# A change to a kernel

A Trainium2 kernel in raw Bass. Each change is traced through the code before it is run; then its result is given, and at the end why.

## The inputs

The reference program's inputs, by name, type and shape:

~~~text
x: float32 [2, 1024, 2048]
ctx_4096: float32 [2, 2048, 2048]
L0_xattn_x1_scale: float32 [1]
L0_xattn_x1_zp: float32 [1]
L0_xattn_x2_scale: float32 [1]
L0_xattn_x2_zp: float32 [1]
L0_ffn_weight: float32 [2048, 2048]
L0_ffn_bias: float32 [2048]
L0_ffn_centroids: float32 [64, 2048]
L0_ffn_assignments: int32 [2048]
~~~

## The kernel

This version passes the check below. Parts that the changes do not touch are left out, as marked.

~~~python
from contextlib import ExitStack
import concourse.bass as bass
from concourse import mybir
ALU = mybir.AluOpType
ACT = mybir.ActivationFunctionType
AX = mybir.AxisListType
F32 = mybir.dt.float32
F16 = mybir.dt.float16
BF16 = mybir.dt.bfloat16
U8 = mybir.dt.uint8
I32 = mybir.dt.int32
P = 128
EPS = 1e-5
TEMPERATURE = 0.1
THRESHOLD = 0.01
ROUND = 1.5 * 2.0 ** 23
ZMAX = 1792.0
XN_SCALE = 1024.0
SPLIT_TOP = 2.0 ** 14
def bass_xattn_ffn(nc, x, xT, ctx_t, params, w_t, cent_t, bias_t, assign_b, out_t):
    M, D = x.shape
    B, NT, HALVES, _, KH, _ = ctx_t.shape
    NK = HALVES * KH
    MB = M // B
    C = cent_t.shape[2]
    G = 512
    MT = MB // P
    OT = w_t.shape[0]
    GB, GA = MB // G, M // G
    T_ALL = B * NT
    assert B == 2 and NK * P == D and NT * P == D and OT == NT and MT == 8 and GB == 2
    y_dram = nc.dram_tensor("y_spill", (NT, P, M), F32, kind="Internal").ap()
    with ExitStack() as ctx:
        def sb(name, shape, dt):
            return ctx.enter_context(nc.sbuf_tensor(name, shape, dt))
        def sem(name):
            return ctx.enter_context(nc.semaphore(name))
        XY = sb("XY", [P, NT, M], F32)
        XYh = XY[:, :, :].rearrange("p n m -> p (n m)").bitcast(F16).rearrange("p (n m) -> p n m", n=NT)
        R0 = sb("R0", [P, 2 * NK * MB], U8)
        RX = sb("RX", [P, 2 * D * 4], U8)
        xu8 = sb("xu8", [P, D], U8)
        xq = sb("xq", [P, D], F16)
        RC = sb("RC", [P, 2, KH * P * 4], U8)
        cu8 = sb("cu8", [P, 2, KH * P], U8)
        RQ = sb("RQ", [P, 2 * NK * P * 2], U8)
        acc0 = sb("acc0", [P, MB], F32)
        ident = sb("ident", [P, P], F16)
        onesN = sb("onesN", [P, P], F32)
        ones16 = sb("ones16", [P, P], F16)
        par = sb("par", [P, 4], F32)
        cst = sb("cst", [P, 16], F32)
        flag = sb("flag", [P, 1], I32)
        dparts = sb("dparts", [P, 2, 3], BF16)
        dres = sb("dres", [P, 2], F32)
        bnst = sb("bnst", [P, 2, 4, 6], F32)
        mv = sb("mv", [P, 2, 2], F32)
        vst = sb("vst", [P, 2, 6], F32)
        bias_sb = sb("bias_sb", [P, OT], F32)
        wst = sb("wst", [P, 3, 8], F32)
        wbits = sb("wbits", [P, 3, 1], I32)
        rsel = sb("rsel", [P, 2, OT], F32)
        osc = sb("osc", [P, 2, 1], F32)
        ctx_f = [RC[:, h, :].bitcast(F32).rearrange("p (k n) -> p k n", k=KH) for h in range(2)]
        cu = [cu8[:, h, :].rearrange("p (k n) -> p k n", k=KH) for h in range(2)]
        q2 = RQ[:, :].bitcast(F16).rearrange("p (s k n) -> p s k n", s=2, k=NK)
        q1T1 = R0[:, :].bitcast(F16).rearrange("p (k m) -> p k m", k=NK)
        xs = RX[:, :].bitcast(F32).rearrange("p (s d) -> p s d", s=2)
        def q1T(b, k):
            if b == 1:
                return q1T1[:, k, :]
            n, h = NT // 2 + k // 2, k % 2
            return XYh[:, n, 2 * MB + h * MB:2 * MB + (h + 1) * MB]
        lnv = RX[:, :].bitcast(F32).rearrange("p (s m) -> p s m", s=4)
        MR, TT, acc1 = lnv[:, 0, :], [lnv[:, 1, :], lnv[:, 2, :]], lnv[:, 3, :]
        accs = [acc0[:, :], acc1]
        w_f = [RC[:, :, :].rearrange("p s n -> p (s n)").bitcast(F32), R0[:, 0:4 * D].bitcast(F32)]
        w_hi = [R0[:, 4 * D + 4 * D * s:4 * D + 4 * D * s + 2 * D].bitcast(F16).rearrange("p (k o) -> p k o", k=NK)
                for s in range(2)]
        w_lo = [R0[:, 6 * D + 4 * D * s:6 * D + 4 * D * s + 2 * D].bitcast(F16).rearrange("p (k o) -> p k o", k=NK)
                for s in range(2)]
        r0_rest = 12 * D
        c_hi = R0[:, r0_rest:r0_rest + 2 * NK * C].bitcast(F16)
        c_lo = R0[:, r0_rest + 2 * NK * C:r0_rest + 4 * NK * C].bitcast(F16)
        onehot = R0[0:C, r0_rest + 4 * NK * C:r0_rest + 4 * NK * C + 2 * D].bitcast(F16)
        c_f = RQ[:, 0:4 * NK * C].bitcast(F32)
        q_bc = RQ[:, 4 * NK * C:4 * NK * C + 2 * M].bitcast(F16)
        yt = xs
        soft = cu8[:, :, :].rearrange("p s n -> p (s n)").bitcast(F32)
        asg_i = xq[0:C, 0:2 * G].bitcast(I32)
        asg_f, asg_n = acc0[0:C, 0:G], acc0[0:C, G:2 * G]
        t_out = [acc0[:, 0:G], acc0[:, G:2 * G]]
        diag = xq[:, :].rearrange("p (t m) -> p t m", m=P)
        sst = sb("sst", [P, 3, MT], F32)
        qsel = sb("qsel", [P, B * MT], F32)
        hmax = sb("hmax", [P, B, C], F16)
        hall = sb("hall", [P, C], F16)
        csel = sb("csel", [C, 1], F16)
        cidx = sb("cidx", [C, 1], F32)
        cidx_i = sb("cidx_i", [C, 1], I32)
        ps = [ctx.enter_context(nc.psum_tensor(f"ps{i}", [P, G], F32)) for i in range(8)]
        ps_t = [ps[4 + h][:, :].bitcast(F16).rearrange("p (k m) -> p k m", m=P) for h in range(2)]
        (x_in0, x_in1, c_in0, c_in1, par_in, xt_in0, xt_in1, misc_in, asg_in, cent_in, w_in0, w_in1, y_in0, y_in1,
         spilled0, spilled1, stored0, stored1) = [sem(n) for n in (
            "x_in0 x_in1 c_in0 c_in1 par_in xt_in0 xt_in1 misc_in asg_in cent_in w_in0 w_in1 y_in0 y_in1 "
            "spilled0 spilled1 stored0 stored1").split()]
        x_in, c_in, w_in, y_in, stored = [x_in0, x_in1], [c_in0, c_in1], [w_in0, w_in1], [y_in0, y_in1], [stored0, stored1]
        xt_in, spilled = [xt_in0, xt_in1], [spilled0, spilled1]
        consts, const_step, const_ready = [sem(n) for n in "consts const_step const_ready".split()]
        stat_step, var_ready, root_ready, rstd_step, norm_ready, u8_ready, xq_ready, tp_ready, q1_ready = [
            sem(n) for n in "stat_step var_ready root_ready rstd_step norm_ready u8_ready xq_ready tp_ready q1_ready".split()]
        cu8_ready, q2_ready, attn_ready, y_ready, acc_ready = [
            sem(n) for n in "cu8_ready q2_ready attn_ready y_ready acc_ready".split()]
# ... lines 114 to 129 left out
        def place(o, g):
            if isinstance(o, int) and o < 2:
                return 1 + 2 * o + g if g < GB else 3 + 2 * o + g
            return GA * o + g + 1
        INV_S1, INV_S2, S12, NZI1, NZI2, D1, D2, SCRATCH = range(8)
        def wait(eng, s, value):
            if not (isinstance(value, int) and value <= 0):
                eng.wait_ge(s, value)
        def apart(eng, value):
            if not isinstance(value, int):
                eng.sem_inc(waited)
        def col(n):
            return cst[:, n:n + 1]
        block = ctx.enter_context(nc.Block())
        @block.sync
        def _(sp):
            def load_x(t, s):
                wait(sp, u8_ready, t - 1)
                sp.dma_start(xs[:, s, :], x[bass.ts(t, P), :]).then_inc(x_in[s], 16)
            def load_ctx(T):
                for h in range(2):
                    wait(sp, cu8_ready, 2 * T - 1 + h)
                    sp.dma_start(ctx_f[h], ctx_all[T, h]).then_inc(c_in[h], 16)
            ctx_all = ctx_t.rearrange("b n h p k m -> (b n) h p k m")
            xT_v = xT.rearrange("(n p) m -> n p m", p=P)
            def load_xT(b, n, s):
                sp.dma_start(XY[:, n, b * MB:(b + 1) * MB], xT_v[n, :, b * MB:(b + 1) * MB]).then_inc(xt_in[s], 16)
            def spill_y(b, n, s):
                wait(sp, y_ready, (b * NT + n + 1) * GB)
                sp.dma_start(y_dram[n, :, b * MB:(b + 1) * MB], XY[:, n, b * MB:(b + 1) * MB]).then_inc(spilled[s], 16)
            sp.dma_start(par[:, :], params).then_inc(par_in, 16)
            load_x(0, 0)
            load_x(1, 1)
            load_ctx(0)
            load_xT(0, 0, 0)
            load_x(2, 0)
            load_x(3, 1)
            with sp.Fori(2, MT // 2) as j:
                for s in range(2):
                    load_x(2 * j + s, s)
            load_x(MT, 0)
            sp.dma_start(bias_sb[:, :], bias_t).then_inc(misc_in, 16)
            def feed0(i, s, last=False):
                for p in range(2):
                    n = 2 * i + p
                    load_ctx(n + 1)
                    if p == 0 and not last:
                        load_x(MT + i + 1, 1 - s)
                    if not (last and p == 1):
                        load_xT(0, n + 1, 1 - p)
                    spill_y(0, n, p)
            with sp.Fori(0, MT // 2 - 1) as j:
                for s in range(2):
                    feed0(2 * j + s, s)
            feed0(MT - 2, 0)
            feed0(MT - 1, 1, last=True)
            wait(sp, attn_ready, NT * GB)
            load_xT(1, 0, 0)
            def feed1(n, p):
                load_ctx(NT + n + 1)
                load_xT(1, n + 1, 1 - p)
                spill_y(1, n, p)
            with sp.Fori(0, NT // 2 - 1) as i:
                for p in range(2):
                    feed1(2 * i + p, p)
            feed1(NT - 2, 0)
            wait(sp, cu8_ready, 2 * T_ALL)
            sp.dma_start(w_f[0], w_t[0]).then_inc(w_in[0], 16)
            spill_y(1, NT - 1, 1)
            wait(sp, attn_ready, T_ALL * GB)
            sp.dma_start(c_f, cent_t.rearrange("p k c -> p (k c)")).then_inc(cent_in, 16)
            sp.dma_start(w_f[1], w_t[1]).then_inc(w_in[1], 16)
            def load_w(o, s):
                wait(sp, wlo_ready, o - 1)
                sp.dma_start(w_f[s], w_t[o]).then_inc(w_in[s], 16)
            def load_y(o, s):
                sp.dma_start(yt[:, s, :], y_dram[o]).then_inc(y_in[s], 16)
            def store(o, s):
                wait(sp, final_step, 2 * GA * (o + 1))
                sp.dma_start(out_t[o], yt[:, s, :]).then_inc(stored[s], 16)
            wait(sp, lo_ready, T_ALL)
            for s in range(2):
                wait(sp, spilled[s], 16 * T_ALL // 2)
            load_y(0, 0)
            load_y(1, 1)
            load_w(2, 0)
            load_w(3, 1)
            for s in range(2):
                store(s, s)
                wait(sp, stored[s], 16)
                load_y(2 + s, s)
            with sp.Fori(1, OT // 2 - 1) as j:
                for s in range(2):
                    o = 2 * j + s
# ... lines 224 to 228 left out
            for g in range(GA):
                wait(sp, final_step, 2 * (GA * (OT - 1) + g + 1))
                sp.dma_start(out_t[OT - 1, :, g * G:(g + 1) * G], yt[:, 1, g * G:(g + 1) * G]).then_inc(stored[1], 16)
            wait(sp, stored[0], 16 * (OT // 2))
            wait(sp, stored[1], 16 * (OT // 2 - 1 + GA))
        @block.gpsimd
        def _(pool):
            pool.memset(ident[:, :], 0.0).then_inc(consts, 1)
            pool.wait_ge(consts, 1)
            pool.affine_select(out=ident[:, :], in_=ident[:, :], compare_op=ALU.not_equal, fill=1.0,
                               base=0, pattern=[[-1, P]], channel_multiplier=1).then_inc(consts, 1)
            pool.memset(onesN[:, :], 1.0 / D).then_inc(consts, 1)
            pool.memset(ones16[:, :], 1.0).then_inc(consts, 1)
            pool.iota(cidx_i[:, :], pattern=[[0, 1]], base=0, channel_multiplier=1).then_inc(consts, 1)
            pool.wait_ge(consts, 5)
            pool.tensor_copy(cidx[:, :], cidx_i[:, :]).then_inc(consts, 1)
            def over_partitions(o, s):
                wait(pool, wmax_ready, o + 1)
                apart(pool, o)
                pool.partition_all_reduce(wst[:, s, 1:2], wst[:, s, 0:1], P, bass.bass_isa.ReduceOp.max).then_inc(wall_ready, 1)
            over_partitions(0, 0)
            pool.wait_ge(cmax_ready, 1)
            pool.partition_all_reduce(wst[:, 2, 1:2], wst[:, 2, 0:1], P, bass.bass_isa.ReduceOp.max).then_inc(call_ready, 1)
            over_partitions(1, 1)
            pool.wait_ge(consts, 6)
            pool.wait_ge(attn_ready, T_ALL * GB)
            pool.wait_ge(varp_ready, GB)
            for h in range(D // G):
                part = slice(h * G, (h + 1) * G)
                pool.dma_start(asg_i, assign_b[:, part]).then_inc(asg_in, 16)
                pool.wait_ge(asg_in, 16 * (h + 1))
                pool.tensor_copy(asg_f, asg_i).then_inc(onehot_step, 1)
                pool.wait_ge(onehot_step, 5 * h + 1)
                pool.tensor_scalar(asg_n, asg_f, 0.0, float(C), ALU.is_lt, ALU.mult).then_inc(onehot_step, 1)
                pool.wait_ge(onehot_step, 5 * h + 2)
                pool.tensor_tensor(asg_f, asg_f, asg_n, ALU.add).then_inc(onehot_step, 1)
                pool.wait_ge(onehot_step, 5 * h + 3)
                pool.tensor_scalar(asg_f, asg_f, 0.0, float(C - 1), ALU.max, ALU.min).then_inc(onehot_step, 1)
                pool.wait_ge(onehot_step, 5 * h + 4)
                pool.tensor_scalar(onehot[:, part], asg_f, cidx[:, 0:1], None, ALU.is_equal).then_inc(onehot_step, 1)
                pool.wait_ge(onehot_step, 5 * h + 5)
            with pool.Fori(1, OT // 2) as j:
                for s in range(2):
                    over_partitions(2 * j + s, s)
        @block.scalar
        def _(act):
            def root(t, s):
                wait(act, var_ready, t + 1)
                act.activation(vst[:, s, 1:2], vst[:, s, 0:1], ACT.Sqrt).then_inc(root_ready, 1)
            def to_u8(t, s):
                wait(act, norm_ready, t + 1)
                wait(act, xq_ready, t)
                act.activation(xu8[:, :], xs[:, s, :], ACT.Identity, bias=par[:, 1:2]).then_inc(u8_ready, 1)
            def place_q1T(b, t, m):
                for h in range(2):
                    wait(act, tp_ready, 2 * t + h + 1)
                    apart(act, m)
                    if b == 0:
                        dst = XYh[:, NT // 2 + 4 * h:NT // 2 + 4 * h + 4, 2 * MB:4 * MB].rearrange(
                            "p n (h m) -> p n h m", h=2)[:, :, :, bass.ts(m, P)]
                        src = ps_t[h].rearrange("p (n h) m -> p n h m", h=2)
                    else:
                        dst, src = q1T1[:, 8 * h:8 * h + 8, bass.ts(m, P)], ps_t[h]
                    act.activation(dst, src, ACT.Copy).then_inc(q1_ready, 1)
            def dequant_ctx(T, p):
                for h in range(2):
                    wait(act, cu8_ready, 2 * T + h + 1)
                    if h == 0:
                        wait(act, attn_ready, (T - 1) * GB)
                    act.activation(q2[:, p, KH * h:KH * (h + 1), :], cu[h], ACT.Identity, bias=col(NZI2)).then_inc(q2_ready, 1)
            def square(b, j, s):
                wait(act, xc_ready, b * NT + j + 1)
                wait(act, accv_ready, b * NT + j - 1)
                apart(act, j)
                act.activation(TT[s], XY[:, j, b * MB:(b + 1) * MB], ACT.Square).then_inc(sq_ready, 1)
            def high(b, j, s):
                wait(act, xn_ready, b * NT + j + 1)
                apart(act, j)
                act.activation(XYh[:, j, 2 * b * MB:(2 * b + 1) * MB], TT[s], ACT.Copy).then_inc(hi_ready, 1)
            def mean_rows(b):
                for g in range(GB):
                    wait(act, mean_ready, GB * b + g + 1)
                    act.activation(MR[:, g * G:(g + 1) * G], ps[4 + g][:, :], ACT.Copy).then_inc(mu_ready, 1)
            def std_rows(b):
                wait(act, vt_ready, b + 1)
                act.activation(TT[0], MR, ACT.Sqrt).then_inc(vroot_ready, 1)
# ... lines 315 to 319 left out
            def rows(t, s):
                root(t + 1, 1 - s)
                to_u8(t, s)
                place_q1T(0, t - 1, t - 1)
            rows(1, 1)
            with act.Fori(1, MT // 2) as j:
                for s in range(2):
                    rows(2 * j + s, s)
            def step0(i, s, last=False):
                if not last:
                    root(MT + i + 1, 1 - s)
                to_u8(MT + i, s)
                if isinstance(i, int) and i == 0:
                    place_q1T(0, MT - 1, MT - 1)
                else:
                    place_q1T(1, MT + i - 1, i - 1)
                dequant_ctx(2 * i + 1, 1)
                dequant_ctx(2 * i + 2, 0)
            for s in range(2):
                step0(s, s)
            with act.Fori(1, MT // 2 - 1) as j:
                for s in range(2):
                    step0(2 * j + s, s)
            step0(MT - 2, 0)
            step0(MT - 1, 1, last=True)
            place_q1T(1, 2 * MT - 1, MT - 1)
            mean_rows(0)
            def square0(i):
                for p in range(2):
                    dequant_ctx(NT + 2 * i + p + 1, 1 - p)
                    for s in range(2):
                        square(0, 4 * i + 2 * p + s, s)
            square0(0)
            with act.Fori(1, NT // 4) as i:
                square0(i)
            std_rows(0)
            with act.Fori(0, NT // 4 - 1) as i:
                for p in range(2):
                    dequant_ctx(NT + NT // 2 + 2 * i + p + 1, 1 - p)
                    for s in range(2):
                        high(0, 4 * i + 2 * p + s, s)
            dequant_ctx(T_ALL - 1, 1)
            for s in range(4):
                high(0, NT - 4 + s, s % 2)
            def high_w(o, s):
                wait(act, wscale_ready, o + 1)
                if isinstance(o, int) and o < 2:
                    act.wait_ge(attn_ready, T_ALL * GB)
                elif isinstance(o, int) and o < 4:
                    act.wait_ge(dense_ready, place(o - 2, GA - 1))
                else:
                    act.wait_ge(dense_ready, GA * (o - 1))
                act.activation(w_hi[s].rearrange("p k o -> p (k o)"), w_f[s], ACT.Identity,
                               scale=wst[:, s, 4:5]).then_inc(whi_ready, 1)
            mean_rows(1)
            high_w(0, 0)
            act.wait_ge(cscale_step, 4)
            act.activation(c_hi, c_f, ACT.Identity, scale=wst[:, 2, 4:5]).then_inc(chi_ready, 1)
            for j in range(6):
                square(1, j, j % 2)
            high_w(1, 1)
            with act.Fori(3, NT // 2) as i:
                for s in range(2):
                    square(1, 2 * i + s, s)
# ... lines 384 to 387 left out
            for b in range(B):
                act.wait_ge(shift_ready, b + 1)
                act.activation(soft, soft, ACT.Exp, scale=wst[:, 2, 6:7]).then_inc(exp_ready, 1)
            for r in range(GA):
                act.wait_ge(qb_ready, r + 1)
                act.activation(q_bc[:, r * G:(r + 1) * G], ps[7 - r % 2][:, :], ACT.Copy).then_inc(qbc_ready, 1)
            def mask_rows(o, s):
                wait(act, osc_ready, o + 1)
                for g in range(GA):
                    act.wait_ge(dense_ready, place(o, g))
                    wait(act, final_step, 2 * (GA * o + g) - 2)
                    apart(act, o)
                    act.activation(t_out[g % 2], ps[banks[s][g]][:, :], ACT.Identity, scale=osc[:, s, :],
                                   bias=bcol(o)).then_inc(masked_ready, 1)
            def bcol(o):
                return rsel[:, 1, o:o + 1] if isinstance(o, int) else rsel[:, 1, bass.ds(o, 1)]
# ... lines 404 to 414 left out
        def _(dve):
            steps = [0]
            def link(ins):
                steps[0] += 1
                ins.then_inc(const_step, 1)
                dve.wait_ge(const_step, steps[0])
            dve.wait_ge(par_in, 16)
            for a, (s, z, inv, nzi, d) in enumerate(((0, 1, INV_S1, NZI1, D1), (2, 3, INV_S2, NZI2, D2))):
                link(dve.reciprocal(col(inv), par[:, s:s + 1]))
                link(dve.tensor_scalar(col(nzi), par[:, z:z + 1], ZMAX, -ZMAX, ALU.min, ALU.max))
                link(dve.tensor_scalar(col(nzi), col(nzi), ROUND, None, ALU.add))
                link(dve.tensor_scalar(col(nzi), col(nzi), ROUND, -1.0, ALU.subtract, ALU.mult))
                link(dve.scalar_tensor_tensor(out=col(d), in0=col(nzi), scalar=-1.0, in1=par[:, z:z + 1],
                                              op0=ALU.mult, op1=ALU.subtract))
                link(dve.tensor_copy(dres[:, a:a + 1], col(d)))
                for part in range(3):
                    link(dve.tensor_copy(dparts[:, a, part:part + 1], dres[:, a:a + 1]))
                    link(dve.tensor_tensor(dres[:, a:a + 1], dres[:, a:a + 1], dparts[:, a, part:part + 1], ALU.subtract))
            link(dve.tensor_tensor(col(S12), par[:, 0:1], par[:, 2:3], ALU.mult))
            link(dve.tensor_scalar(col(SCRATCH), col(D1), 0.0, None, ALU.not_equal))
            link(dve.tensor_scalar(col(SCRATCH + 1), col(D2), 0.0, None, ALU.not_equal))
            dve.tensor_tensor(flag[:, :], col(SCRATCH), col(SCRATCH + 1), ALU.add).then_inc(const_ready, 1)
            def stats(t, s):
                dve.wait_ge(x_in[s], 16 * (t // 2 + 1))
                for c in range(4):
                    last = dve.bn_stats(bnst[:, s, c, :], xs[:, s, c * 512:(c + 1) * 512])
                last.then_inc(stat_step, 1)
                dve.wait_ge(stat_step, 2 * t + 1)
                apart(dve, t)
                dve.bn_aggr(mv[:, s, :], bnst[:, s, :, :].rearrange("p a b -> p (a b)")).then_inc(stat_step, 1)
                dve.wait_ge(stat_step, 2 * t + 2)
                dve.tensor_scalar(vst[:, s, 0:1], mv[:, s, 1:2], EPS, None, ALU.add).then_inc(var_ready, 1)
            def normalise(t, s):
                v, r, y, a = [vst[:, s, n:n + 1] for n in range(4)]
                dve.wait_ge(root_ready, t + 1)
                dve.reciprocal(y, r).then_inc(rstd_step, 1)
                dve.wait_ge(rstd_step, 4 * t + 1)
                dve.scalar_tensor_tensor(out=a, in0=y, scalar=v, in1=y, op0=ALU.mult, op1=ALU.mult).then_inc(rstd_step, 1)
                dve.wait_ge(rstd_step, 4 * t + 2)
                dve.tensor_scalar(a, a, -0.5, 1.5, ALU.mult, ALU.add).then_inc(rstd_step, 1)
                dve.wait_ge(rstd_step, 4 * t + 3)
                dve.scalar_tensor_tensor(out=a, in0=a, scalar=y, in1=col(INV_S1), op0=ALU.mult, op1=ALU.mult).then_inc(rstd_step, 1)
                dve.wait_ge(rstd_step, 4 * t + 4)
                dve.tensor_scalar(xs[:, s, :], xs[:, s, :], mv[:, s, 0:1], a, ALU.subtract, ALU.mult).then_inc(norm_ready, 1)
            def to_f16(t):
                dve.wait_ge(u8_ready, t + 1)
                wait(dve, tp_ready, 2 * t)
                dve.tensor_scalar(xq[:, :], xu8[:, :], col(NZI1), None, ALU.add).then_inc(xq_ready, 1)
            def quant_ctx(T):
                for h in range(2):
                    dve.wait_ge(c_in[h], 16 * (T + 1))
                    wait(dve, q2_ready, 2 * T - 1 + h)
                    dve.tensor_scalar(cu[h], ctx_f[h], col(INV_S2), par[:, 3:4], ALU.mult, ALU.add).then_inc(cu8_ready, 1)
            def add_attention(b, n, p):
                for g in range(GB):
                    dve.wait_ge(attn_ready, GB * (b * NT + n) + g + 1)
                    if g == 0:
                        dve.wait_ge(xt_in[p], 8 * (b * NT + n - p) + 16)
                    yv = XY[:, n, b * MB + g * G:b * MB + (g + 1) * G]
                    dve.scalar_tensor_tensor(out=yv, in0=ps[2 * p + g][:, :], scalar=col(S12), in1=yv,
                                             op0=ALU.mult, op1=ALU.add).then_inc(y_ready, 1)
            def add_sum(b, n):
                dve.wait_ge(y_ready, GB * (b * NT + n + 1))
                yv = XY[:, n, b * MB:(b + 1) * MB]
                if isinstance(n, int) and n == 0:
                    dve.tensor_copy(accs[b], yv).then_inc(acc_ready, 1)
                else:
                    dve.wait_ge(acc_ready, b * NT + n)
                    dve.tensor_tensor(accs[b], accs[b], yv, ALU.add).then_inc(acc_ready, 1)
            def centre(b, j, s):
                dve.wait_ge(spilled[s], 8 * (b * NT + j - s) + 16)
                v = XY[:, j, b * MB:(b + 1) * MB]
                dve.tensor_tensor(v, v, MR, ALU.subtract).then_inc(xc_ready, 1)
            def add_square(b, j, s):
                dve.wait_ge(sq_ready, b * NT + j + 1)
                if isinstance(j, int) and j == 0:
                    dve.tensor_copy(accs[b], TT[s]).then_inc(accv_ready, 1)
                else:
                    dve.wait_ge(accv_ready, b * NT + j)
                    dve.tensor_tensor(accs[b], accs[b], TT[s], ALU.add).then_inc(accv_ready, 1)
            def inverse_std(b):
                base = 4 * b
                for g in range(GB):
                    dve.wait_ge(varp_ready, GB * b + g + 1)
                    last = dve.tensor_scalar(MR[:, g * G:(g + 1) * G], ps[4 + g][:, :], EPS, None, ALU.add)
                last.then_inc(vt_ready, 1)
                dve.wait_ge(vroot_ready, b + 1)
                dve.reciprocal(TT[0], TT[0]).then_inc(r_step, 1)
                dve.wait_ge(r_step, base + 1)
                dve.tensor_tensor(TT[1], TT[0], TT[0], ALU.mult).then_inc(r_step, 1)
                dve.wait_ge(r_step, base + 2)
                dve.scalar_tensor_tensor(out=MR, in0=TT[1], scalar=-0.5, in1=MR, op0=ALU.mult, op1=ALU.mult).then_inc(r_step, 1)
                dve.wait_ge(r_step, base + 3)
                dve.scalar_tensor_tensor(out=MR, in0=MR, scalar=1.5, in1=TT[0], op0=ALU.add, op1=ALU.mult).then_inc(r_step, 1)
                dve.wait_ge(r_step, base + 4)
            def scale_rows(b, j, s):
                wait(dve, hi_ready, b * NT + j - 1)
                wait(dve, lo_ready, b * NT + j - 1)
                dve.scalar_tensor_tensor(out=TT[s], in0=XY[:, j, b * MB:(b + 1) * MB], scalar=XN_SCALE, in1=MR,
                                         op0=ALU.mult, op1=ALU.mult).then_inc(xn_ready, 1)
            def low(b, j, s):
                dve.wait_ge(hi_ready, b * NT + j + 1)
                dve.tensor_tensor(XYh[:, j, (2 * b + 1) * MB:(2 * b + 2) * MB], TT[s],
                                  XYh[:, j, 2 * b * MB:(2 * b + 1) * MB], ALU.subtract).then_inc(lo_ready, 1)
            stats(0, 0)
            stats(1, 1)
            normalise(0, 0)
            quant_ctx(0)
            def rows(t, s):
                stats(t + 1, 1 - s)
                to_f16(t - 1)
                normalise(t, s)
            rows(1, 1)
            with dve.Fori(1, MT // 2) as j:
                for s in range(2):
                    rows(2 * j + s, s)
            def step0(i, s, last=False):
                if not last:
                    stats(MT + i + 1, 1 - s)
                to_f16(MT + i - 1)
                normalise(MT + i, s)
                for p in range(2):
                    n = 2 * i + p
                    quant_ctx(n + 1)
                    add_attention(0, n, p)
                    add_sum(0, n)
            for s in range(2):
                step0(s, s)
            with dve.Fori(1, MT // 2 - 1) as j:
                for s in range(2):
                    step0(2 * j + s, s)
            step0(MT - 2, 0)
            step0(MT - 1, 1, last=True)
            to_f16(2 * MT - 1)
            dve.wait_ge(mu_ready, GB)
            def half1(i, j, part):
                for p in range(2):
                    n = 2 * i + p
                    if not (isinstance(n, int) and n == NT - 1):
                        quant_ctx(NT + n + 1)
                    for s in range(2):
                        part(2 * j + p, s)
                    add_attention(1, n, p)
                    add_sum(1, n)
            def centre_part(jj, s):
                j = 2 * jj + s
                centre(0, j, s)
                if isinstance(j, int) and j == 0:
                    return
                add_square(0, j - 1, 1 - s)
            def scale_part(jj, s):
                j = 2 * jj + s
                scale_rows(0, j, s)
                if isinstance(j, int) and j == 0:
                    return
                low(0, j - 1, 1 - s)
            half1(0, 0, centre_part)
            with dve.Fori(1, NT // 4) as i:
                half1(i, i, centre_part)
            add_square(0, NT - 1, 1)
            inverse_std(0)
            half1(NT // 4, 0, scale_part)
            with dve.Fori(1, NT // 4 - 1) as i:
                half1(NT // 4 + i, i, scale_part)
            half1(NT // 2 - 1, NT // 4 - 1, scale_part)
            low(0, NT - 1, 1)
            def scale_chain(slot, from_sem, count, step, base):
                big, e, inv_e, sc, inv = [wst[:, slot, n:n + 1] for n in (1, 2, 3, 4, 5)]
                dve.wait_ge(from_sem, count)
                dve.tensor_scalar(big, big, 2.0 ** -100, None, ALU.max).then_inc(step, 1)
                dve.wait_ge(step, base + 1)
                dve.tensor_scalar(wbits[:, slot, :], big.bitcast(I32), 0x7F800000, None, ALU.bitwise_and).then_inc(step, 1)
                dve.wait_ge(step, base + 2)
                e = wbits[:, slot, :].bitcast(F32)
                dve.reciprocal(inv_e, e).then_inc(step, 1)
                dve.wait_ge(step, base + 3)
                dve.tensor_scalar(inv, e, 1.0 / SPLIT_TOP / XN_SCALE, None, ALU.mult)
                return inv_e, sc
            def scale_w(o, s):
                inv_e, sc = scale_chain(s, wall_ready, o + 1, wscale_step, 3 * o)
                dve.tensor_scalar(sc, inv_e, SPLIT_TOP, None, ALU.mult).then_inc(wscale_ready, 1)
            def max_w(o, s):
                dve.wait_ge(w_in[s], 16 * (o // 2 + 1))
                dve.tensor_reduce(wst[:, s, 0:1], w_f[s], AX.X, ALU.max, apply_absolute_value=True).then_inc(wmax_ready, 1)
            def low_w(o, s):
                dve.wait_ge(whi_ready, o + 1)
                dve.scalar_tensor_tensor(out=w_lo[s].rearrange("p k o -> p (k o)"), in0=w_f[s], scalar=wst[:, s, 4:5],
                                         in1=w_hi[s].rearrange("p k o -> p (k o)"), op0=ALU.mult, op1=ALU.subtract)\
                   .then_inc(wlo_ready, 1)
            def centre1(i):
                for s in range(2):
                    j = 2 * i + s
                    centre(1, j, s)
                    if not (isinstance(j, int) and j == 0):
                        add_square(1, j - 1, 1 - s)
            def scale1(i):
                for s in range(2):
                    j = 2 * i + s
                    scale_rows(1, j, s)
                    if not (isinstance(j, int) and j == 0):
                        low(1, j - 1, 1 - s)
# ... lines 616 to 619 left out
            inv_e, sc = scale_chain(2, call_ready, 1, cscale_step, 0)
            dve.tensor_scalar(sc, inv_e, SPLIT_TOP, None, ALU.mult).then_inc(cscale_step, 1)
            dve.wait_ge(cscale_step, 4)
            dve.tensor_scalar(wst[:, 2, 6:7], wst[:, 2, 5:6], 1.0 / TEMPERATURE, None, ALU.mult).then_inc(clo_ready, 1)
            low_w(0, 0)
            dve.wait_ge(chi_ready, 1)
            dve.scalar_tensor_tensor(out=c_lo, in0=c_f, scalar=sc, in1=c_hi, op0=ALU.mult, op1=ALU.subtract).then_inc(clo_ready, 1)
            dve.wait_ge(mu_ready, 2 * GB)
            centre1(0)
            centre1(1)
# ... lines 630 to 643 left out
            def wide(v):
                return v.unsqueeze(2).to_broadcast([P, MT, C])
            def slink(ins, count=[0]):
                count[0] += 1
                ins.then_inc(soft_step, 1)
                dve.wait_ge(soft_step, count[0])
            for b in range(B):
                lg = ps[6 + b][:, :].rearrange("p (t c) -> p t c", c=C)
                dve.wait_ge(logit_ready, b + 1)
                slink(dve.tensor_reduce(mx, lg, AX.X, ALU.max))
                dve.tensor_tensor(sv, lg, wide(mx), ALU.subtract).then_inc(shift_ready, 1)
                dve.wait_ge(exp_ready, b + 1)
                slink(dve.tensor_reduce(sm, sv, AX.X, ALU.add))
# ... lines 657 to 663 left out
            for t in range(B * MT):
                last = dve.tensor_scalar(diag[:, t, :], ident[:, :], qsel[:, t:t + 1], None, ALU.mult)
            last.then_inc(diag_ready, 1)
            dve.wait_ge(count_ready, 1)
            dve.tensor_scalar(csel[:, :], ps[6][0:C, 0:1], 0.0, None, ALU.is_gt).then_inc(csel_ready, 1)
# ... lines 669 to 671 left out
            dve.wait_ge(rsel_ready, 1)
            dve.tensor_tensor(rsel[:, 1, :], rsel[:, 0, :], bias_sb[:, :], ALU.mult).then_inc(rsel_ready, 1)
            dve.wait_ge(rsel_ready, 2)
            dve.wait_ge(qbc_ready, GA)
            def out_scale(o, s):
                wait(dve, masked_ready, GA * (o - 1))
                dve.wait_ge(wscale_ready, o + 1)
                r = rsel[:, 0, o:o + 1] if isinstance(o, int) else rsel[:, 0, bass.ds(o, 1)]
                dve.tensor_tensor(osc[:, s, :], wst[:, s, 5:6], r, ALU.mult).then_inc(osc_ready, 1)
            def finish(o, s):
                dve.wait_ge(y_in[s], 16 * (o // 2 + 1))
                for g in range(GA):
                    n = GA * o + g
                    dve.wait_ge(masked_ready, n + 1)
                    dve.tensor_tensor(t_out[g % 2], t_out[g % 2], q_bc[:, g * G:(g + 1) * G], ALU.mult).then_inc(final_step, 1)
                    dve.wait_ge(final_step, 2 * n + 1)
                    yv = yt[:, s, g * G:(g + 1) * G]
                    dve.tensor_tensor(yv, yv, t_out[g % 2], ALU.add).then_inc(final_step, 1)
            def finish_and_next(o, s, more=True):
                out_scale(o, s)
                if more:
                    max_w(o + 2, s)
                finish(o, s)
                if more:
                    scale_w(o + 2, s)
                    low_w(o + 2, s)
# ... lines 698 to 705 left out
        def _(pe):
            def transposes(t):
                pe.wait_ge(xq_ready, t + 1)
                for h in range(2):
                    wait(pe, q1_ready, 2 * t - 1 + h)
                    for k in range(8):
                        last = pe.transpose(ps_t[h][:, k, :], xq[:, (8 * h + k) * P:(8 * h + k + 1) * P], ident[:, :])
                    last.then_inc(tp_ready, 1)
            def attention(b, n, p, frac):
                T = b * NT + n
                pe.wait_ge(q2_ready, 2 * T + 2)
                for g in range(GB):
                    wait(pe, y_ready, GB * (T - 2) + g + 1)
                    acc = ps[2 * p + g][:, :]
                    if frac:
# ... lines 721 to 729 left out
                    for k in range(NK):
                        last = pe.matmul(acc, q2[:, p, k, :], q1T(b, k)[:, g * G:(g + 1) * G],
                                         start=(k == 0 and not frac), stop=(k == NK - 1))
                    last.then_inc(attn_ready, 1)
            def mean(b, done, s, count):
                for g in range(GB):
                    if g == 0:
                        pe.wait_ge(done, count)
                    pe.matmul(ps[4 + g][:, :], onesN[:, :], accs[b][:, g * G:(g + 1) * G], start=True, stop=True).then_inc(s, 1)
# ... lines 739 to 741 left out
            def batch0(frac):
                def step0(i):
                    transposes(MT - 1 + i)
                    if isinstance(i, int) and i == 0:
                        pe.wait_ge(q1_ready, 2 * MT)
                    attention(0, 2 * i, 0, frac)
                    attention(0, 2 * i + 1, 1, frac)
                step0(0)
                with pe.Fori(1, MT) as i:
                    step0(i)
            def batch1(frac):
                with pe.Fori(0, NT // 4) as i:
                    for p in range(2):
                        attention(1, 2 * i + p, p, frac)
                mean(0, accv_ready, varp_ready, NT)
                with pe.Fori(NT // 4, NT // 2) as i:
                    for p in range(2):
                        attention(1, 2 * i + p, p, frac)
            pe.wait_ge(const_ready, 1)
            fraction = pe.value_load(flag[0:1, 0:1], min_val=0, max_val=2)
            def either(part):
                with pe.If(fraction != 0):
                    part(True)
                with pe.Else():
                    part(False)
# ... lines 767 to 772 left out
            def logits(b):
                for t in range(MT):
                    acc = ps[6 + b][:, t * C:(t + 1) * C]
                    for k in range(NK):
                        hi = XYh[:, k, 2 * b * MB + t * P:2 * b * MB + (t + 1) * P]
                        lo = XYh[:, k, (2 * b + 1) * MB + t * P:(2 * b + 1) * MB + (t + 1) * P]
                        ch, cl = c_hi[:, k * C:(k + 1) * C], c_lo[:, k * C:(k + 1) * C]
                        pe.matmul(acc, hi, ch, start=(k == 0), stop=False)
                        pe.matmul(acc, hi, cl, start=False, stop=False)
                        last = pe.matmul(acc, lo, ch, start=False, stop=(k == NK - 1))
                last.then_inc(logit_ready, 1)
            def dense(s, g, follow=False):
                b, mg = g // GB, g % GB
                acc = ps[banks[s][g]][:, :]
                for k in range(NK):
                    if follow:
                        pe.wait_ge(lo_ready, NT + k + 1)
                    hi = XYh[:, k, 2 * b * MB + mg * G:2 * b * MB + (mg + 1) * G]
                    lo = XYh[:, k, (2 * b + 1) * MB + mg * G:(2 * b + 1) * MB + (mg + 1) * G]
                    pe.matmul(acc, w_hi[s][:, k, :], hi, start=(k == 0), stop=False)
                    pe.matmul(acc, w_hi[s][:, k, :], lo, start=False, stop=False)
                    last = pe.matmul(acc, w_lo[s][:, k, :], hi, start=False, stop=(k == NK - 1))
                last.then_inc(dense_ready, 1)
            pe.wait_ge(lo_ready, NT)
            pe.wait_ge(clo_ready, 2)
# ... lines 798 to 810 left out
            for o in range(OT):
                last = pe.matmul(ps[6][:, 64 + o:65 + o], onehot[:, o * P:(o + 1) * P], csel[:, :], start=True, stop=True)
            last.then_inc(rows_ready, 1)
            pe.wait_ge(diag_ready, 1)
            pe.wait_ge(rsel_ready, 1)
            for r in range(GA):
                wait(pe, qbc_ready, r - 1)
                for c in range(G // P):
                    last = pe.matmul(ps[7 - r % 2][:, c * P:(c + 1) * P], ones16[:, :], diag[:, r * (G // P) + c, :],
                                     start=True, stop=True)
                last.then_inc(qb_ready, 1)
            pe.wait_ge(qbc_ready, GA)
            for g in range(2, GA):
# ... lines 824 to 831 left out
def kernel(x, ctx_4096, L0_xattn_x1_scale, L0_xattn_x1_zp, L0_xattn_x2_scale, L0_xattn_x2_zp,
# ... lines 833 to 852 left out
    args = [nc.dram_tensor(f"in_{k}", a.shape, mybir.dt.from_np(a.dtype), kind="ExternalInput").ap()
            for k, a in arrays.items()]
    args.append(nc.dram_tensor("out_t", (n, P, b * rows), F32, kind="ExternalOutput").ap())
# ... lines 856 to 860 left out
~~~

## The check

Each version is built for the chip and then run in the instruction-level simulator with its race detector on. The run must end, and the outputs must be finite and agree with the reference within bounds. A version can fail by a data race, a semaphore race, a deadlock, NaN or inf, wrong values, a read of memory that it has not written, or a refusal by the build. The simulator fills memory that was never written with NaN and refuses most reads of bytes that still belong to an earlier tile.

## Change 1, to the kernel above

~~~diff
--- before.py
+++ after.py
@@ -65,7 +65,12 @@
         cu = [cu8[:, h, :].rearrange("p (k n) -> p k n", k=KH) for h in range(2)]
         q2 = RQ[:, :].bitcast(F16).rearrange("p (s k n) -> p s k n", s=2, k=NK)
         q1T1 = R0[:, :].bitcast(F16).rearrange("p (k m) -> p k m", k=NK)
-        xs = RX[:, :].bitcast(F32).rearrange("p (s d) -> p s d", s=2)
+        yt = RX[:, :].bitcast(F32).rearrange("p (s d) -> p s d", s=2)
+        XR = 4
+        def xs(t):
+            return XY[:, bass.ds(2 * (t % XR), 2), MB:2 * MB]
+        def xs_part(t, c):
+            return XY[:, 2 * (t % XR) + c // 2, MB + (c % 2) * G:MB + (c % 2) * G + G]
         def q1T(b, k):
             if b == 1:
                 return q1T1[:, k, :]
@@ -85,7 +90,6 @@
         onehot = R0[0:C, r0_rest + 4 * NK * C:r0_rest + 4 * NK * C + 2 * D].bitcast(F16)
         c_f = RQ[:, 0:4 * NK * C].bitcast(F32)
         q_bc = RQ[:, 4 * NK * C:4 * NK * C + 2 * M].bitcast(F16)
-        yt = xs
         soft = cu8[:, :, :].rearrange("p s n -> p (s n)").bitcast(F32)
         asg_i = xq[0:C, 0:2 * G].bitcast(I32)
         asg_f, asg_n = acc0[0:C, 0:G], acc0[0:C, G:2 * G]
@@ -144,8 +148,9 @@
         @block.sync
         def _(sp):
             def load_x(t, s):
-                wait(sp, u8_ready, t - 1)
-                sp.dma_start(xs[:, s, :], x[bass.ts(t, P), :]).then_inc(x_in[s], 16)
+                wait(sp, u8_ready, t - XR + 1)
+                wait(sp, x_in[s], 8 * (t - s))
+                sp.dma_start(xs(t), x[bass.ts(t, P), :].rearrange("p (h m) -> p h m", h=2)).then_inc(x_in[s], 16)
             def load_ctx(T):
                 for h in range(2):
                     wait(sp, cu8_ready, 2 * T - 1 + h)
@@ -154,17 +159,15 @@
             xT_v = xT.rearrange("(n p) m -> n p m", p=P)
             def load_xT(b, n, s):
                 sp.dma_start(XY[:, n, b * MB:(b + 1) * MB], xT_v[n, :, b * MB:(b + 1) * MB]).then_inc(xt_in[s], 16)
-            def spill_y(b, n, s):
-                wait(sp, y_ready, (b * NT + n + 1) * GB)
-                sp.dma_start(y_dram[n, :, b * MB:(b + 1) * MB], XY[:, n, b * MB:(b + 1) * MB]).then_inc(spilled[s], 16)
             sp.dma_start(par[:, :], params).then_inc(par_in, 16)
             load_x(0, 0)
             load_x(1, 1)
             load_ctx(0)
             load_xT(0, 0, 0)
-            load_x(2, 0)
-            load_x(3, 1)
-            with sp.Fori(2, MT // 2) as j:
+            with sp.Fori(1, XR // 2) as j:
+                for s in range(2):
+                    load_x(2 * j + s, s)
+            with sp.Fori(XR // 2, MT // 2) as j:
                 for s in range(2):
                     load_x(2 * j + s, s)
             load_x(MT, 0)
@@ -177,7 +180,6 @@
                         load_x(MT + i + 1, 1 - s)
                     if not (last and p == 1):
                         load_xT(0, n + 1, 1 - p)
-                    spill_y(0, n, p)
             with sp.Fori(0, MT // 2 - 1) as j:
                 for s in range(2):
                     feed0(2 * j + s, s)
@@ -188,14 +190,12 @@
             def feed1(n, p):
                 load_ctx(NT + n + 1)
                 load_xT(1, n + 1, 1 - p)
-                spill_y(1, n, p)
             with sp.Fori(0, NT // 2 - 1) as i:
                 for p in range(2):
                     feed1(2 * i + p, p)
             feed1(NT - 2, 0)
             wait(sp, cu8_ready, 2 * T_ALL)
             sp.dma_start(w_f[0], w_t[0]).then_inc(w_in[0], 16)
-            spill_y(1, NT - 1, 1)
             wait(sp, attn_ready, T_ALL * GB)
             sp.dma_start(c_f, cent_t.rearrange("p k c -> p (k c)")).then_inc(cent_in, 16)
             sp.dma_start(w_f[1], w_t[1]).then_inc(w_in[1], 16)
@@ -246,6 +246,14 @@
                 wait(pool, wmax_ready, o + 1)
                 apart(pool, o)
                 pool.partition_all_reduce(wst[:, s, 1:2], wst[:, s, 0:1], P, bass.bass_isa.ReduceOp.max).then_inc(wall_ready, 1)
+            def spill_y(b, n, s):
+                wait(pool, y_ready, (b * NT + n + 1) * GB)
+                apart(pool, n)
+                pool.dma_start(y_dram[n, :, b * MB:(b + 1) * MB], XY[:, n, b * MB:(b + 1) * MB]).then_inc(spilled[s], 16)
+            for b in range(B):
+                with pool.Fori(0, NT // 2) as i:
+                    for s in range(2):
+                        spill_y(b, 2 * i + s, s)
             over_partitions(0, 0)
             pool.wait_ge(cmax_ready, 1)
             pool.partition_all_reduce(wst[:, 2, 1:2], wst[:, 2, 0:1], P, bass.bass_isa.ReduceOp.max).then_inc(call_ready, 1)
@@ -278,7 +286,8 @@
             def to_u8(t, s):
                 wait(act, norm_ready, t + 1)
                 wait(act, xq_ready, t)
-                act.activation(xu8[:, :], xs[:, s, :], ACT.Identity, bias=par[:, 1:2]).then_inc(u8_ready, 1)
+                apart(act, t)
+                act.activation(xu8[:, :].rearrange("p (h m) -> p h m", h=2), xs(t), ACT.Identity, bias=par[:, 1:2]).then_inc(u8_ready, 1)
             def place_q1T(b, t, m):
                 for h in range(2):
                     wait(act, tp_ready, 2 * t + h + 1)
@@ -296,6 +305,11 @@
                     if h == 0:
                         wait(act, attn_ready, (T - 1) * GB)
                     act.activation(q2[:, p, KH * h:KH * (h + 1), :], cu[h], ACT.Identity, bias=col(NZI2)).then_inc(q2_ready, 1)
+            def quant_ctx(T):
+                for h in range(2):
+                    act.wait_ge(c_in[h], 16 * (T + 1))
+                    wait(act, q2_ready, 2 * T - 1 + h)
+                    act.activation(cu[h], ctx_f[h], ACT.Identity, scale=col(INV_S2), bias=par[:, 3:4]).then_inc(cu8_ready, 1)
             def square(b, j, s):
                 wait(act, xc_ready, b * NT + j + 1)
                 wait(act, accv_ready, b * NT + j - 1)
@@ -346,6 +360,7 @@
             mean_rows(0)
             def square0(i):
                 for p in range(2):
+                    quant_ctx(NT + 2 * i + p + 1)
                     dequant_ctx(NT + 2 * i + p + 1, 1 - p)
                     for s in range(2):
                         square(0, 4 * i + 2 * p + s, s)
@@ -355,9 +370,11 @@
             std_rows(0)
             with act.Fori(0, NT // 4 - 1) as i:
                 for p in range(2):
+                    quant_ctx(NT + NT // 2 + 2 * i + p + 1)
                     dequant_ctx(NT + NT // 2 + 2 * i + p + 1, 1 - p)
                     for s in range(2):
                         high(0, 4 * i + 2 * p + s, s)
+            quant_ctx(T_ALL - 1)
             dequant_ctx(T_ALL - 1, 1)
             for s in range(4):
                 high(0, NT - 4 + s, s % 2)
@@ -435,9 +452,10 @@
             link(dve.tensor_scalar(col(SCRATCH + 1), col(D2), 0.0, None, ALU.not_equal))
             dve.tensor_tensor(flag[:, :], col(SCRATCH), col(SCRATCH + 1), ALU.add).then_inc(const_ready, 1)
             def stats(t, s):
-                dve.wait_ge(x_in[s], 16 * (t // 2 + 1))
+                dve.wait_ge(x_in[s], 8 * (t - s) + 16)
+                apart(dve, t)
                 for c in range(4):
-                    last = dve.bn_stats(bnst[:, s, c, :], xs[:, s, c * 512:(c + 1) * 512])
+                    last = dve.bn_stats(bnst[:, s, c, :], xs_part(t, c))
                 last.then_inc(stat_step, 1)
                 dve.wait_ge(stat_step, 2 * t + 1)
                 apart(dve, t)
@@ -455,7 +473,7 @@
                 dve.wait_ge(rstd_step, 4 * t + 3)
                 dve.scalar_tensor_tensor(out=a, in0=a, scalar=y, in1=col(INV_S1), op0=ALU.mult, op1=ALU.mult).then_inc(rstd_step, 1)
                 dve.wait_ge(rstd_step, 4 * t + 4)
-                dve.tensor_scalar(xs[:, s, :], xs[:, s, :], mv[:, s, 0:1], a, ALU.subtract, ALU.mult).then_inc(norm_ready, 1)
+                dve.tensor_scalar(xs(t), xs(t), mv[:, s, 0:1], a, ALU.subtract, ALU.mult).then_inc(norm_ready, 1)
             def to_f16(t):
                 dve.wait_ge(u8_ready, t + 1)
                 wait(dve, tp_ready, 2 * t)
@@ -550,8 +568,6 @@
             def half1(i, j, part):
                 for p in range(2):
                     n = 2 * i + p
-                    if not (isinstance(n, int) and n == NT - 1):
-                        quant_ctx(NT + n + 1)
                     for s in range(2):
                         part(2 * j + p, s)
                     add_attention(1, n, p)
@@ -574,9 +590,8 @@
             add_square(0, NT - 1, 1)
             inverse_std(0)
             half1(NT // 4, 0, scale_part)
-            with dve.Fori(1, NT // 4 - 1) as i:
+            with dve.Fori(1, NT // 4) as i:
                 half1(NT // 4 + i, i, scale_part)
-            half1(NT // 2 - 1, NT // 4 - 1, scale_part)
             low(0, NT - 1, 1)
             def scale_chain(slot, from_sem, count, step, base):
                 big, e, inv_e, sc, inv = [wst[:, slot, n:n + 1] for n in (1, 2, 3, 4, 5)]
~~~

### Trace

1. Hunks in order.
- `xs` changes from the two-slot RX view to a ring in XY: rows 2*(t%4) and the next, columns MB to 2*MB. `yt` now names RX, and the old alias is dropped.
- `load_x`: waits `u8_ready` t-3 and the new `x_in[s]` 8*(t-s). Tiles 2 and 3 load in `Fori(1, 2)`.
- `spill_y` leaves SP (feed0, feed1, tail) and goes to the Pool queue, 32 spills before `over_partitions(0, 0)`.
- `to_u8`, `stats` and `normalise` take the ring. `stats` gets a new wait expression and `apart`.
- ACT gains `quant_ctx`, called for T=17..31; DVE loses it in `half1`, and the scale loop absorbs its last trip.

2. Names and shapes. NT=16, MB=1024, G=512, D=2048. `xs(t)` is [128, 2, 1024]; x[bass.ts(t,P)] rearranged with h=2 is the same; the `xu8` view matches. `xs_part(t, c)` for c=0..3 gives row 2r with columns MB and MB+512, then row 2r+1 with the same: all 2048 elements in order. Partitions come from dim 0 alone. XY is fp32, so the operands stay aligned. No allocation changes in size. `yt` is defined before its uses in `load_y`, `store` and `finish`.

3. Does the ring overlap anything live? Slots use rows 0..7 of the batch 1 half. `q1T(0, k)` uses `n = NT // 2 + k // 2`, rows 8..15 of that half, and `place_q1T` writes the same rows. `load_xT(0, ...)` writes columns 0 to MB. `lnv` in RX (MR, TT, acc1) no longer shares with x. Rows are disjoint until `load_xT(1, ...)`.

4. Ring reuse. Tile 4 goes into tile 0's slot: `u8_ready` >= 1, so ACT has read tile 0, after DVE's `norm_ready`. Tile 8: `u8_ready` >= 5, tile 4 read. Tile 15: `u8_ready` >= 12, tile 11 read. `stats`: t=0 waits 16, t=2 waits 32, t=3 waits 8*2+16=32, t=15 waits 128; these equal the old 16*(t//2+1). The new `x_in[s]` wait gives 16 for t=2 and 64 for t=8, so only one x load per semaphore is in flight.

5. Does `load_xT(1, n)` overwrite a live x tile? The first comes after `attn_ready` 32. PE ran `transposes(14)` before the last two attentions, so tile 12 (rows 0, 1), tile 13 (2, 3) and tile 14 (4, 5) have been read. Tile 15 sits in rows 6 and 7. Row 6 is loaded in `feed1(5, 1)`, after `load_ctx(22)` waits `cu8_ready` 43 and 44, the quantising of T=21. ACT quantises 18 and later only after `square(0, 0)`, which needs `xc_ready` 1; DVE's centre follows `to_f16(15)`, which waits `u8_ready` 16. The chain orders tile 15's read before the load.

6. `Fori(1, XR // 2)` with XR=4 has the single trip j=1. The helper skips only integers: `isinstance(value, int) and value <= 0`. If j is a loop value, t=2 asks `u8_ready` >= -1 and t=3 asks >= 0. The old code loaded tiles 2 and 3 with plain integers and positive waits. Taken as a signed comparison, -1 passes at once; taken as unsigned it would never pass. The Trainium skill does not say how a negative register target compares. The arithmetic is that of a satisfied condition, but this remains the least certain operand. The `%` on a loop value is likewise new, beside the `//` already used on o.

7. Two engines now increment `cu8_ready`. DVE's last is T=16 in `step0(7)`, reaching 34. Can ACT's first increment overtake it? `step0(MT - 1, 1, last=True)` on ACT runs `dequant_ctx(16, 0)`, which waits 33 and then 34, before `quant_ctx(17)`. All DVE increments are therefore observed first. ACT then makes 35 and 36, up to 64 for T=31, which is `2 * T_ALL` for `w_f[0]`.

8. Buffers of `quant_ctx`. Half h waits `c_in[h]` 16*(T+1), then `q2_ready` 2T-1+h; for T=17 that is 33 and 34, so `dequant_ctx(16)` has read cu[h]. `load_ctx(18)` waits 35 and 36 before overwriting `ctx_f`. Both scale and bias as [P,1] operands appear already in `mask_rows`, and an Identity into uint8 in `to_u8`. The Trainium skill states that the activation's affine is one fused multiply-add with a single rounding, whereas DVE rounded its product and sum. Some values at a rounding boundary may move one step; rare, small against a bounded check.

9. Coverage: square0 for i=0..3 does 17..24, the next loop 25..30, then 31. DVE's scale calls are i=4 peeled, then `Fori(1, NT // 4)` giving n=10..15 with j=4..15. All rows are done once.

10. Deadlock over batch 1. ACT `quant_ctx(17)` needs SP's `load_ctx(17)`, which needs `attn_ready` 32 and `cu8_ready` 34. `dequant_ctx(18)` needs `attn_ready` 34: T=16, whose q2 is made in step0. DVE at half1(0), p=1 needs `sq_ready` 3 after that dequant, available. In the middle, PE's `mean(0, ...)` follows attention T=23, whose q2 comes in square0(3); `dequant_ctx(24)` waits 46, T=22, already possible. Near the end, `dequant_ctx(31)` waits 60, T=29, which needs DVE to have added T=27; that half1 trip needs highs up to row 6, issued in ACT's second trip. No cycle appears.

11. Spills on Pool. The queue blocks on `y_ready` 2 up to 64 before `over_partitions(0, 0)`. Nothing DVE or PE needs up to `y_ready` 64 comes from later Pool work: constants come before, and `wall_ready` feeds only the weight scales. `centre(b, j)` still waits `spilled`, and each semaphore reaches 256, the value before `load_y(0, 0)`. DMA may read SBUF and write DRAM from this queue.

12. Removed waits: `y_ready` on SP. `spill_y(0, n-1)` used to hold `load_xT(0, n+1)` until row n-1 had been added, hence landed on the same `xt_in`. Now `load_ctx(n+1)` proves quantising of T=n, after the addition of n-2. So xT loads n-1 and n+1 share one semaphore, with no wait on `xt_in` between them. Can the wait for row n-1 be met by increments of n+1?

13. The Trainium skill warns that two DMAs in flight sharing one semaphore can fill each other's count and that one queue gives no completion order. For the check: the version before has the same form in `spilled`, where spills n and n+2 are issued with no wait on `spilled` between, while `centre(0, 0)` waits 16. That version passes the race detector, so a single queue with equal transfers is evidently tolerated there. The new xT form is on SP alone with equal sizes. It remains the second risk rather than a demonstrated failure. The spills keep this form on Pool's one queue.

14. Omitted lines 767-772 hold calls around the phase change; nothing printed contradicts them. Weighing: memory ranges, counts, loop coverage and cycles close. Open are shared `xt_in` increments (a possible semaphore race) and the -1 wait (a possible hang). The riskiest new access, the x ring under `load_xT(1, ...)`, is closed by `cu8_ready` in `load_ctx`. The forecast is that it should pass, with moderate confidence.

Verdict before the run: it passes the check (chance of passing: 62 in 100).

### Result

The version failed with a semaphore race.

~~~text
SemaphoreRace: DVE (I-2488) waits for semaphore $114 spilled0 >= 16, which can be met by Pool (I-531) (incremented it to 16) and also by Pool (I-531) (incremented it to 128): on hardware the wait may pass after either.
~~~

## Trying a fix

DVE's `centre(0, 0, 0)` waits for `spilled0` >= 16, the count of `spill_y(0, 0, 0)`. Both numbers in the message come from Pool's one looped spill DMA: 16 is row 0, 128 is row 14, the eighth even row. Pool waits only for `y_ready`, so row 14 is issued without proof that row 0 has landed, and its increment is ordered neither after DVE's wait nor after the counted one. The change set this off by moving the spills to a queue with no awaited loads between them; step 13 named the form but dismissed it. A repair can order each spill's increment after its predecessor's on that semaphore. Waiting in `spill_y` covers every `centre`. `load_xT` lost its hold through `spill_y` and gets the same wait on `xt_in`.

~~~diff
--- before.py
+++ after.py
@@ -159,4 +159,5 @@
             xT_v = xT.rearrange("(n p) m -> n p m", p=P)
             def load_xT(b, n, s):
+                wait(sp, xt_in[s], 8 * (b * NT + n - s))
                 sp.dma_start(XY[:, n, b * MB:(b + 1) * MB], xT_v[n, :, b * MB:(b + 1) * MB]).then_inc(xt_in[s], 16)
             sp.dma_start(par[:, :], params).then_inc(par_in, 16)
@@ -249,4 +250,5 @@
             def spill_y(b, n, s):
                 wait(pool, y_ready, (b * NT + n + 1) * GB)
+                wait(pool, spilled[s], 8 * (b * NT + n - s))
                 apart(pool, n)
                 pool.dma_start(y_dram[n, :, b * MB:(b + 1) * MB], XY[:, n, b * MB:(b + 1) * MB]).then_inc(spilled[s], 16)
~~~

Spill row n now asks for 8 * (b * NT + n - s): 0 for row 0, 16 for row 2, 112 for row 14, 128 for batch 1's first. Each increment thus follows those that `centre` counts. The `xt_in` waits follow the same arithmetic, and both await only DMAs already issued, so no cycle arises. Zero as a loop value is a small risk. A fault hidden later, in the ring or the left-out lines, is the larger one. Chance of passing: 82 in 100.

The patched version passed the check.

The run confirms that waiting on `spilled[s]` before each spill, together with the new `xt_in` wait, gives a version that passes; the patched version was not run on a chip. The spill wait cures the fault. It gives up the overlap of spills on one semaphore, while the two semaphores still allow two in flight. The `load_xT` wait was not tested alone, and no run reported a race on `xt_in`.

## Why change 1 failed

The deciding rule is that an increment which a wait did not count must be ordered after that wait, or after the increments that the wait did count. The message shows it broken: the wait for 16 can be met by the increment to 16 and also by the one to 128.

Before the change the spills stood on SP among context and xT loads that DVE awaits. Order along that queue likely protected them; no message shows it.

A chip could be harmed: the Trainium skill's DMA page states that another DMA's early engine completions can fill the count. `centre` could then subtract `MR` in XY while the spill still reads it. That the slow spill occurs is not run.

The trace in hindsight. Step 13 went wrong. It saw the form, then dismissed it because a single queue is "evidently tolerated there". That was evidence about SP, where the spills were interleaved with loads that other engines wait for. The skill page denies FIFO completion for SP as well, so the form in the kernel before the change is not thereby safe on a chip.

Step 11 visited the moved spills but checked the absence of deadlock, the total of 256 and that this queue may issue such DMAs, not the intermediate counts. Eight increments of 16 against a wait for 16, with only `y_ready` before each issue, were printed.

The patched version adds a wait in `load_xT`, though no run had failed on `xt_in`. The expression `t - XR + 1` that step 6 doubts stays in the patched version and did not stop it; whether it ever becomes a wait for -1 is not shown.

To carry over. When a change moves DMAs to another issuing queue, recheck every wait on an intermediate value of their semaphore: look for what orders each later increment after that wait or after the increments that it counts, for example a wait on the previous full count before the next issue, and do not carry over a checker pass from the old queue.
